# A change to a kernel

A Trainium2 kernel in Tile for eight cores. Each change is traced through the code before it is run; then its result is given, and at the end why.

## The inputs

From the reference program:

~~~python
kernel_name = 'mk_macaron_d1_jaxref_r8_b718cc'
~~~

The reference program's inputs, by name, type and shape, before any split over the cores:

~~~text
L0_attn_x: bfloat16 [8, 256, 128]
L0_attn_W_q: bfloat16 [128, 128]
L0_attn_W_k: bfloat16 [128, 128]
L0_attn_W_v: bfloat16 [128, 128]
L0_attn_W_o: bfloat16 [128, 128]
L0_ffn_gate_w: bfloat16 [8, 128]
L0_ffn_shared_gate: bfloat16 [256, 128]
L0_ffn_shared_up: bfloat16 [256, 128]
L0_ffn_shared_down: bfloat16 [128, 256]
L0_ffn_r_gate: bfloat16 [8, 256, 128]
L0_ffn_r_up: bfloat16 [8, 256, 128]
L0_ffn_r_down: bfloat16 [8, 128, 256]
~~~

## The kernel

This version passes the check below.

~~~python
import math
import numpy as np
import concourse.bass as bass
from concourse import mybir
from concourse.libnrt import ArmIdentity
from concourse.kernels.custom_comms.operand import get_peer_info
A = mybir.AluOpType
F = mybir.ActivationFunctionType
X = mybir.AxisListType.X
BF = mybir.dt.bfloat16
F16 = mybir.dt.float16
F32 = mybir.dt.float32
U32 = mybir.dt.uint32
H = 128
NE = 8
EPS = 1e-5
CAP = 64
NS = NE * CAP
SAFE = 70.0**2
GROUPS = [list(range(8))]
ET = mybir.EngineType
def input_shard_spec():
    return {"L0_attn_x": (("core_a", "core_b", "hbm"), None, None)}
def _tables():
    import ml_dtypes
    d = np.arange(H) % 8
    freq = np.exp(-math.log(10000.0) * (2.0 * (d // 2)) / 8.0)
    col = np.arange(256)
    pos = 2 * (col % 128) + col // 128
    ang = freq[:, None] * pos[None, :]
    c = np.cos(ang)
    s = np.sin(ang) * np.where(d % 2 == 0, -1.0, 1.0)[:, None]
    sc = 8.0**-0.25
    cs = np.stack([c * sc, c * sc, s * sc, s * sc], axis=1).reshape(H, 4 * 256)
    i = np.arange(H)
    jm = np.stack([i % 32 // 8 == j for j in range(4)], axis=1)
    slots = np.tile(CAP * np.arange(NE), (H, 2))
    experts = np.tile(np.arange(NE), (H, 1))
    id1 = np.concatenate([np.eye(H), jm, experts, slots], axis=1)
    swap = np.eye(H)[i ^ 1]
    block = i[:, None] // 8 == i[None, :] // 8
    before = i[:, None] < i[None, :]
    id2 = np.concatenate([before, block, swap], axis=1)
    return [t.astype(ml_dtypes.bfloat16) for t in (id1, id2, cs)]
class Ctx:
    pass
def kernel(tc, ins, outs):
    nc = tc.nc
    V, S, P, T = nc.vector, nc.scalar, nc.gpsimd, nc.tensor
    out = outs[0]
    id1_np, id2_np, cs_np = _tables()
    id1_d = nc.inline_tensor(id1_np, name="mk_const_id1")
    id2_d = nc.inline_tensor(id2_np, name="mk_const_id2")
    cb_d = nc.inline_tensor(cs_np, name="mk_const_cs")
    with (
        tc.sbuf_pool(name="w", bufs=1) as wp,
        tc.sbuf_pool(name="f1", bufs=1) as sp1,
        tc.sbuf_pool(name="at", bufs=1) as sp2,
        tc.sbuf_pool(name="f3", bufs=1) as sp3,
    ):
        pools = (sp1, sp2, sp3)
        k = Ctx()
        def wt(name, shape, dt=BF):
            return wp.tile(shape, dt, name=name)
        k.x = wt("x", [128, 2, H])
        id1 = wt("id1", [128, 156])
        id2 = wt("id2", [128, 384])
        cb = wt("cb", [128, 1024])
        cf = wt("cf", [128, 12], F32)
        gw = wt("gw", [8, H])
        sgn = wt("sgn", [128, 2, 128])
        sun = wt("sun", [128, 2, 128])
        sdn = wt("sdn", [128, 256])
        wn = wt("wn", [128, 4, 128])
        sgT = wt("sgT", [128, 1, 256])
        suT = wt("suT", [128, 1, 256])
        sdT = wt("sdT", [128, 2, 128])
        rgT = wt("rgT", [128, 1, 2048])
        ruT = wt("ruT", [128, 1, 2048])
        rdT = wt("rdT", [128, 2, 1024])
        wT = wt("wT", [128, 4, 128])
        xin = ins["L0_attn_x"][:, :, :].rearrange("b t h -> (b t) h")
        nc.sync.dma_start(out=k.x[:], in_=xin.rearrange("(p j) h -> p j h", j=2))
        def tr(t, ap, eng=nc.sync):
            eng.dma_start_transpose(out=t[:], in_=ap)
        nc.scalar.dma_start(out=id1[:], in_=id1_d[:, :])
        P.dma_start(out=gw[:], in_=ins["L0_ffn_gate_w"][:, :])
        nc.scalar.dma_start(out=sgn[:], in_=ins["L0_ffn_shared_gate"][:, :].rearrange("(p f) h -> p f h", f=2))
        nc.sync.dma_start(out=sun[:], in_=ins["L0_ffn_shared_up"][:, :].rearrange("(p f) h -> p f h", f=2))
        P.dma_start(out=id2[:], in_=id2_d[:, :])
        nc.sync.dma_start(out=sdn[:], in_=ins["L0_ffn_shared_down"][:, :])
        tr(ruT, ins["L0_ffn_r_up"][:, :, :].rearrange("e f h -> (e f) h"))
        tr(rgT, ins["L0_ffn_r_gate"][:, :, :].rearrange("e f h -> (e f) h"))
        tr(rdT, ins["L0_ffn_r_down"][:, :, :].rearrange("e h f -> (e h) f"))
        for i, w in enumerate("qkvo"):
            nc.sync.dma_start(out=wn[:, i], in_=ins["L0_attn_W_" + w][:, :])
        nc.sync.dma_start(out=cb[:], in_=cb_d[:, :])
        ident = id1[:, 0:128]
        slot0 = id1[:, 140:156]
        before = id2[:, 0:128]
        block = id2[:, 128:256]
        swap = id2[:, 256:384]
        ctab = cb[:, 0:512].rearrange("p (a t) -> p a t", a=2)
        stab = cb[:, 512:1024].rearrange("p (a t) -> p a t", a=2)
        jmask = cf[:, 0:4]
        experts = cf[:, 4:12]
        mh = wt("mh", [128, 2], F32)
        V.memset(mh[:], -0.5)
        mhalf = mh[:]
        wqT, wkT, wvT, woT = (wT[:, i] for i in range(4))
        every = wt("every", [128, 8, 256])
        junk = wt("junk", [128, 512])
        V.memset(junk[:], 0.0)
        preload = wt("preload", [128, 1], F32)
        S.activation(preload[:], junk[:, 0:1], F.Silu)
        ones = wt("ones", [128, 128])
        V.memset(ones[:], 1.0)
        vaug = wt("vaug", [128, 2, 16, 9])
        V.memset(vaug[:], 1.0)
        iota = wt("iota", [128, NS], F16)
        P.iota(iota[:], pattern=[[1, NS]], base=0, channel_multiplier=0, allow_small_or_imprecise_dtypes=True)
        gwT = wt("gwT", [128, 8])
        nsg = wt("nsg", [128, 8], F32)
        gwc = wt("gwc", [8, 128], F32)
        gws = wt("gws", [8, 1], F32)
        gwn = wt("gwn", [8, 2, 128])
        gwT2 = wt("gwT2", [128, 2, 8])
        wog = wt("wog", [128, 2, 8])
        wsw = wt("wsw", [128, 2, 128])
        m8b = wt("m8b", [128, 2, 8], F32)
        lgs = wt("lgs", [128, 2, 8], F32)
        ixb_ = wt("ixb_", [128, 2, 8], U32)
        def warm(dst, n, rhs=None):
            for _ in range(n):
                T.matmul(
                    dst, lhsT=junk[:, 0:128], rhs=junk[:] if rhs is None else rhs,
                    start=True, stop=True, skip_group_check=True,
                )
        def stats(sp, xt, n):
            st = sp.tile([128, 2, 6], F32, name=f"st{n}")
            mv = sp.tile([128, 2, 2], F32, name=f"mv{n}")
            rs = sp.tile([128, 2], F32, name=f"rs{n}")
            ve = sp.tile([128, 2], F32, name=f"ve{n}")
            for j in range(2):
                V.bn_stats(st[:, j], xt[:, j])
            for j in range(2):
                V.bn_aggr(mv[:, j], st[:, j])
            V.tensor_scalar(ve[:], mv[:, :, 1], EPS, None, A.add)
            P.tensor_tensor(rs[:], ve[:], mhalf, A.pow)
            return mv, rs
        def pick(lg, m8, ix):
            for j in range(2):
                V.max(m8[:, j], lg[:, j])
            for j in range(2):
                V.max_index(ix[:, j], m8[:, j], lg[:, j])
        def ffn(xt, n, out_dt, lgin=None):
            first = n == 1
            sp = pools[n - 1]
            with tc.psum_pool(name=f"fp{n}", bufs=1, reuse_waits="tile") as pp:
                def ps(name, tag, shape, dt=F32):
                    bufs = {"misc": 1, "gu": 4}.get(tag, 1)
                    return pp.tile(shape, dt, name=f"{name}{n}", tag=tag, bufs=bufs)
                def sb(name, shape, dt=BF):
                    return sp.tile(shape, dt, name=f"{name}{n}")
                accf = ps("warm", "acc", [128, 512])[:]
                if first:
                    m8, ix = sb("m8", [128, 2, 8], F32), sb("ix", [128, 2, 8], U32)
                    warm(accf, 5)
                    px = ps("px", "gu", [128, 2, 128], BF)
                    xT = sb("xT", [128, 2, 128])
                    for j in range(2):
                        T.transpose(px[:, j], xt[:, j], ident)
                    S.copy(xT[:], px[:])
                    pg = ps("pg", "misc", [128, 8], BF)
                    T.transpose(pg[:], gw[:], ident[0:8, 0:8])
                    warm(accf, 1)
                else:
                    m8, ix = m8b, ixb_
                mv, rs = stats(sp, xt, n)
                y = sb("y", [128, 2, H])
                for j in range(2):
                    P.tensor_scalar(y[:, j], xt[:, j], mv[:, j, 0:1], rs[:, j : j + 1], A.subtract, A.mult)
                if not first:
                    pick(lgin, m8, ix)
                if first:
                    V.tensor_copy(cf[:], id1[:, 128:140])
                    V.tensor_copy(gwT[:], pg[:])
                    center_gate()
                    lg = ps("lg", "gu", [128, 3, 8])
                    for j in range(2):
                        T.matmul(lg[:, j], lhsT=xT[:, j], rhs=gwT[:], start=True, stop=True)
                    T.matmul(lg[:, 2], lhsT=ones[:], rhs=gwT[:], start=True, stop=True)
                    p1 = ps("p1", "gu", [128, 6, 128], BF)
                    for f in range(2):
                        T.transpose(p1[:, f], sgn[:, f], ident)
                        T.transpose(p1[:, 2 + f], sun[:, f], ident)
                        T.transpose(p1[:, 4 + f], sdn[:].rearrange("p (c f) -> p f c", f=2)[:, f], ident)
                    warm(accf, 1)
                    S.copy(sgT[:, 0], p1[:, 0:2].rearrange("p a b -> p (a b)"))
                    S.copy(suT[:, 0], p1[:, 2:4].rearrange("p a b -> p (a b)"))
                    S.copy(sdT[:], p1[:, 4:6])
                    L = sb("L", [128, 2, 8], F32)
                    V.tensor_scalar(nsg[:], lg[:, 2], -1.0, None, A.mult)
                    for j in range(2):
                        V.scalar_tensor_tensor(L[:, j], nsg[:], mv[:, j, 0:1], lg[:, j], A.mult, A.add)
                    pick(L, m8, ix)
                oh = sb("oh", [128, 2, 8])
                sel = sb("sel", [128, 2, 8], F32)
                slot = sb("slot", [128, 2], F32)
                flag = sb("flag", [1, 1], mybir.dt.int32)
                z = sb("z", [128, 2], F32)
                th = sb("th", [128, 2], F32)
                rss = sb("rss", [128, 2], F32)
                D = sb("D", [128, 2, NS])
                ys = sb("ys", [128, 2, H])
                V.tensor_tensor(
                    oh[:], experts[:, None, :].broadcast_to([128, 2, 8]), ix[:, :, 0:1].broadcast_to([128, 2, 8]), A.is_equal
                )
                pos = ps("pos", "misc", [128, 3, 8])
                ohf = oh[:].rearrange("p j e -> p (j e)")
                posf = pos[:, 0:2].rearrange("p j e -> p (j e)")
                T.matmul(posf, lhsT=ident, rhs=slot0, start=True, stop=False, skip_group_check=True)
                T.matmul(posf, lhsT=before, rhs=ohf, start=False, stop=False, skip_group_check=True)
                T.matmul(pos[:, 1], lhsT=ones[:], rhs=oh[:, 0], start=False, stop=True, skip_group_check=True)
                for j in range(2):
                    T.matmul(pos[:, 2], lhsT=ones[:], rhs=oh[:, j], start=False, stop=(j == 1), skip_group_check=True)
                V.tensor_tensor(z[:], m8[:, :, 0], rs[:], A.mult)
                S.activation(th[:], z[:], F.Tanh, scale=0.5)
                warm(accf, 2)
                V.tensor_tensor(sel[:], oh[:], pos[:, 0:2], A.mult)
                V.tensor_reduce(flag[:], pos[0:1, 2], X, A.max)
                V.tensor_reduce(slot[:], sel[:], X, A.add)
                V.scalar_tensor_tensor(rss[:], th[:], 1.0, rs[:], A.add, A.mult)
                keep = sb("keep", [128, 1], F32)
                P.memset(keep[:], 1.0)
                dT = ps("dT", "acc", [128, 2, 4, 128], BF)
                Dt = sb("Dt", [128, 2, 4, 128])
                nb = sb("nb", [128, 1], F32)
                def flip(j):
                    for r in range(4):
                        T.transpose(dT[:, j, r], D[:, j, r * 128 : r * 128 + 128], ident)
                V.tensor_scalar(D[:, 0], iota[:], slot[:, 0:1], None, A.is_equal)
                V.scalar_tensor_tensor(nb[:], mv[:, 1, 0:1], -1.0, rss[:, 1:2], A.mult, A.mult)
                V.tensor_scalar(D[:, 1], iota[:], slot[:, 1:2], None, A.is_equal)
                V.tensor_scalar(ys[:, 0], xt[:, 0], mv[:, 0, 0:1], rss[:, 0:1], A.subtract, A.mult)
                S.activation(ys[:, 1], xt[:, 1], F.Identity, bias=nb[:], scale=rss[:, 1:2])
                rv = nc.values_load(flag[:], min_val=0, max_val=256)
                with tc.If(rv > CAP):
                    routed_exact(sb, ps, xt, ix, ys, keep)
                for j in range(2):
                    flip(j)
                pT = ps("pT", "misc", [128, 2, 128], BF)
                yT = sb("yT", [128, 2, 128])
                V.tensor_scalar(
                    Dt[:].rearrange("p a b c -> p (a b c)"), dT[:].rearrange("p a b c -> p (a b c)"), keep[:], None, A.mult
                )
                yTf = yT[:].rearrange("p j t -> p (j t)")
                xe = sb("xe", [128, NS])
                hf = NS // 2
                for q in range(2):
                    pe = ps(f"pe{q}", ("gs", "us")[q], [128, hf])
                    c = slice(q * hf, q * hf + hf)
                    for j in range(2):
                        T.matmul(pe[:], lhsT=ys[:, j], rhs=D[:, j, c], start=(j == 0), stop=(j == 1))
                    S.activation(xe[:, c], pe[:], F.Copy, scale=0.5)
                for j in range(2):
                    T.transpose(pT[:, j], y[:, j], ident)
                V.tensor_copy(yT[:], pT[:])
                ss = sb("ss", [128, 2, 256])
                hs = sb("hs", [128, 2, 256])
                h = sb("h", [128, 2, 2, hf])
                sg = sb("sg", [128, 2, 2, hf])
                ob = sb("ob", [128, 4, 128])
                def expand(t, w, q, f):
                    for i in range(4):
                        e = q * 4 + i
                        c = e * 256 + f * 128
                        T.matmul(
                            t[:, i * CAP : i * CAP + CAP], lhsT=w[:, 0, c : c + 128], rhs=xe[:, e * CAP : e * CAP + CAP],
                            start=True, stop=True,
                        )
                gs = ps("gs", "gs", [128, 2, 256])
                us = ps("us", "us", [128, 2, 256])
                def shared(t, w):
                    for f in range(2):
                        T.matmul(t[:, f], lhsT=w[:, 0, f * 128 : f * 128 + 128], rhs=yTf, start=True, stop=True)
                for q in range(2):
                    for f in range(2):
                        tags = ("acc", "misc") if (q, f) == (1, 0) else ("gu", "gu")
                        g = ps("g", tags[0], [128, hf])
                        u = ps("u", tags[1], [128, hf])
                        expand(g, rgT, q, f)
                        S.activation(sg[:, q, f], g[:], F.Silu)
                        expand(u, ruT, q, f)
                        V.tensor_tensor(h[:, q, f], sg[:, q, f], u[:], A.mult)
                        if (q, f) == (0, 1):
                            shared(gs, sgT)
                        elif (q, f) == (1, 0):
                            shared(us, suT)
                S.activation(ss[:], gs[:], F.Silu)
                for j in range(2):
                    c = slice(j * 128, j * 128 + 128)
                    V.tensor_tensor(hs[:, :, c], ss[:, :, c], us[:, :, c], A.mult)
                acc = [ps("acc0", "acc", [128, 128]), ps("acc1", "gs", [128, 128])]
                o = [ps(f"o{q}", "gu", [128, 2, 128]) for q in range(2)]
                def down(t, q, f):
                    for i in range(4):
                        e = q * 4 + i
                        b = (e % 2) * CAP
                        T.matmul(
                            t[b : b + CAP, i // 2], lhsT=h[:, q, f, i * CAP : i * CAP + CAP],
                            rhs=rdT[:, f, e * 128 : e * 128 + 128], start=(f == 0 and i < 2), stop=(f == 1),
                            tile_position=(0, b), skip_group_check=True,
                        )
                def scatter(j, q):
                    for r in range(2 * q, 2 * q + 2):
                        T.matmul(acc[j][:], lhsT=Dt[:, j, r], rhs=ob[:, r], start=(r == 0), stop=(r == 3))
                for q in range(2):
                    for f in range(2):
                        down(o[q], q, f)
                    S.copy(ob[:, 2 * q : 2 * q + 2], o[q][:])
                for j in range(2):
                    scatter(j, 0)
                for j in range(2):
                    for fs in range(2):
                        T.matmul(acc[j][:], lhsT=hs[:, fs, j * 128 : j * 128 + 128], rhs=sdT[:, fs], start=False, stop=False)
                for j in range(2):
                    scatter(j, 1)
                if first:
                    prep_late(ps)
                xo = wt(f"xo{n}", [128, 2, H], out_dt)
                for j in range(2):
                    V.scalar_tensor_tensor(xo[:, j], acc[j][:], 0.5, xt[:, j], A.mult, A.add)
            return xo
        def routed_exact(sb, ps, xt, ix, ys, keep):
            idf = sb("idf", [128, 2], F32)
            dg = sb("dg", [128, 2, 128])
            ixs = sb("ixs", [128, 256])
            yst = sb("yst", [128, 256])
            M = sb("M", [128, 256])
            xm = sb("xm", [128, 256])
            sg = sb("sgx", [128, 256])
            h = sb("hx", [128, 2, 256])
            V.memset(keep[:], 0.0)
            V.tensor_copy(idf[:], ix[:, :, 0])
            pt = ps("xt", "misc", [128, 2, 128], BF)
            pi = ps("xi", "gu", [128, 2, 128])
            gu = ps("xg", "gu", [128, 2, 256])
            for j in range(2):
                V.tensor_scalar(dg[:, j], ident, idf[:, j : j + 1], None, A.mult)
                T.transpose(pt[:, j], ys[:, j], ident)
                T.matmul(pi[:, j], lhsT=ones[:], rhs=dg[:, j], start=True, stop=True)
            V.tensor_scalar(yst[:], pt[:].rearrange("p j t -> p (j t)"), 0.5, None, A.mult)
            V.tensor_copy(ixs[:], pi[:].rearrange("p j t -> p (j t)"))
            with tc.For_i(0, NE) as e:
                V.tensor_scalar(M[:], ixs[:], experts[:, bass.ds(e, 1)], None, A.is_equal)
                V.tensor_tensor(xm[:], yst[:], M[:], A.mult)
                for f in range(2):
                    c = bass.ds(e * 256 + f * 128, 128)
                    T.matmul(gu[:, 0], lhsT=rgT[:, 0, c], rhs=xm[:], start=True, stop=True)
                    T.matmul(gu[:, 1], lhsT=ruT[:, 0, c], rhs=xm[:], start=True, stop=True)
                    S.activation(sg[:], gu[:, 0], F.Silu)
                    V.tensor_tensor(h[:, f], sg[:], gu[:, 1], A.mult)
                for j in range(2):
                    for f in range(2):
                        T.matmul(
                            pi[:, j], lhsT=h[:, f, j * 128 : j * 128 + 128], rhs=rdT[:, f, bass.ds(e * 128, 128)],
                            start=(f == 0), stop=(f == 1),
                        )
                    V.scalar_tensor_tensor(xt[:, j], pi[:, j], 0.5, xt[:, j], A.mult, A.add)
        late = {}
        def prep_late(ps):
            p2 = ps("p2", "gu", [128, 4, 128], BF)
            p3 = ps("p3", "gu", [128, 2, 128])
            pg = ps("pg2", "misc", [128, 2, 8], BF)
            for i in range(2):
                T.transpose(pg[:, i], gwn[:, i], ident[0:8, 0:8])
            S.copy(gwT2[:], pg[:])
            for i in range(4):
                T.transpose(p2[:, i], wn[:, i], ident)
            for i in range(2):
                T.matmul(p3[:, i], lhsT=wn[:, i], rhs=swap, start=True, stop=True)
            S.activation(preload[:], ones[:, 0:1], F.Exp)
            S.copy(wT[:], p2[:])
            S.copy(wsw[:], p3[:])
        def center_gate():
            V.tensor_reduce(gws[:], gw[:], X, A.add)
            P.tensor_scalar(gws[:], gws[:], 1.0 / H, None, A.mult)
            P.tensor_tensor(gwc[:], gw[:], gws[:].broadcast_to([8, 128]), A.subtract)
            P.tensor_copy(gwn[:, 0], gwc[:])
            P.tensor_tensor(gwn[:, 1], gwc[:], gwn[:, 0], A.subtract)
        def attn(xt):
            n = 2
            sp = pools[1]
            with tc.psum_pool(name="ap", bufs=1, reuse_waits="tile") as pp:
                def sb(name, shape, dt=BF):
                    return sp.tile(shape, dt, name=f"a_{name}")
                def ps(name, tag, shape, dt=F32):
                    return pp.tile(shape, dt, name=f"p_{name}", tag=tag, bufs={"s": 3, "m": 2}[tag])
                t1, t2, q, sq = (sb(nm, [128, 2, 256]) for nm in ("t1", "t2", "q", "sq"))
                km = sb("km", [128, 4, 256])
                E = sb("E", [128, 4, 4, 2, 256])
                a = sb("a", [128, 2, H])
                mv, rs = stats(sp, xt, n)
                P.memset(every[:], 0.0)
                junkp = ps("junk", "s", [128, 512])[:]
                pw = ps("wog", "m", [128, 8])
                for i in range(2):
                    T.matmul(pw[:], lhsT=wn[:, 3], rhs=gwT2[:, i], start=(i == 0), stop=(i == 1))
                warm(junkp, 6)
                xc = sb("xc", [128, 2, H])
                dg = sb("dg", [128, 2, 128])
                yT = sb("yT", [128, 2, 128])
                for j in range(2):
                    V.tensor_scalar(xc[:, j], xt[:, j], mv[:, j, 0:1], None, A.subtract)
                V.tensor_copy(wog[:, 0], pw[:])
                V.tensor_tensor(wog[:, 1], pw[:], wog[:, 0], A.subtract)
                for j in range(2):
                    V.tensor_scalar(dg[:, j], ident, rs[:, j : j + 1], None, A.mult)
                py = ps("yT", "m", [128, 2, 128])
                for j in range(2):
                    T.matmul(py[:, j], lhsT=xc[:, j], rhs=dg[:, j], start=True, stop=True)
                warm(junkp, 2)
                S.copy(yT[:], py[:])
                yTf = yT[:].rearrange("p j t -> p (j t)")
                for i, plain in ((1, wkT), (0, wqT)):
                    pb = ps(f"pb{i}", "s", [128, 256])
                    T.matmul(pb[:], lhsT=wsw[:, i], rhs=yTf, start=True, stop=True)
                    pa = ps(f"pa{i}", "s" if i else "m", [128, 256])
                    T.matmul(pa[:], lhsT=plain, rhs=yTf, start=True, stop=True)
                    V.tensor_tensor(t2[:, i], stab[:, i], pb[:], A.mult)
                    V.tensor_tensor(t1[:, i], ctab[:, i], pa[:], A.mult)
                    V.tensor_tensor(q[:, i], t1[:, i], t2[:, i], A.add)
                    if i:
                        S.activation(km[:, 0], q[:, 1], F.Copy, scale=jmask[:, 0:1])
                pv = ps("pv", "m", [128, 2, 128])
                for j in range(2):
                    T.matmul(pv[:, j], lhsT=yT[:, j], rhs=wvT, start=True, stop=True)
                P.tensor_tensor(sq[:], q[:], q[:], A.mult)
                for j in range(1, 4):
                    V.tensor_scalar(km[:, j], q[:, 1], jmask[:, j : j + 1], None, A.mult)
                V.tensor_copy(vaug[:, :, :, 0:8], pv[:].rearrange("p j (h d) -> p j h d", d=8))
                nm2 = sb("nm2", [128, 2], F32)
                safe = sb("safe", [128, 1])
                o = ps("o", "m", [128, 2, 16, 9])
                begun = [True]
                def scores(j, gp):
                    st = ps("st", "s", [128, 2, 2, 256])
                    for i in range(2):
                        for gg in range(2):
                            r = 32 * (2 * gp + gg)
                            T.matmul(
                                st[:, gg, i], lhsT=km[r : r + 32, j, i * 128 : i * 128 + 128],
                                rhs=q[r : r + 32, 0], start=True, stop=True, tile_position=(r, 0),
                            )
                    if (j, gp) == (3, 1):
                        for gg in range(2):
                            S.activation(E[:, j, 2 * gp + gg], st[:, gg], F.Exp)
                    else:
                        S.activation(E[:, j, 2 * gp : 2 * gp + 2], st[:], F.Exp)
                def values(j, gp):
                    for gg in range(2):
                        g = 2 * gp + gg
                        for lt in range(2):
                            for i in range(2):
                                T.matmul(
                                    o[:, lt, 4 * g + j], lhsT=E[:, j, g, i, lt * 128 : lt * 128 + 128],
                                    rhs=vaug[:, i, 4 * g + j], start=begun[0], stop=(i == 1), skip_group_check=True,
                                )
                                begun[0] = False
                units = [(j, gp) for j in range(4) for gp in range(2)]
                for u in range(2):
                    scores(*units[u])
                hi = sb("xhi", [128, 2, 128])
                lo = sb("xlo", [128, 2, 128])
                xT = sb("xT", [128, 4, 128])
                flag = sb("flag", [1, 1], mybir.dt.int32)
                for u in range(8):
                    if u + 2 < 8:
                        scores(*units[u + 2])
                    if u == 0:
                        V.tensor_copy(hi[:], xt[:])
                        V.tensor_tensor(lo[:], xt[:], hi[:], A.subtract)
                    if u == 2:
                        n2 = ps("n2", "m", [128, 2, 256])
                        T.matmul(
                            n2[:].rearrange("p a t -> p (a t)"), lhsT=block, rhs=sq[:].rearrange("p a t -> p (a t)"),
                            start=True, stop=True,
                        )
                        V.tensor_reduce(nm2[:], n2[:], X, A.max)
                        V.tensor_scalar(safe[:], nm2[:, 0:1], nm2[:, 1:2], SAFE, A.mult, A.is_le)
                    if u == 4:
                        pf = ps("flag", "m", [1, 1])
                        T.matmul(pf[:], lhsT=safe[:], rhs=ones[:, 0:1], start=True, stop=True)
                        V.tensor_scalar(flag[:], pf[:], 128.0, None, A.subtract)
                    if u == 3:
                        px = ps("px", "m", [128, 4, 128], BF)
                        for j in range(2):
                            T.transpose(px[:, j], hi[:, j], ident)
                            T.transpose(px[:, 2 + j], lo[:, j], ident)
                        V.tensor_copy(xT[:], px[:])
                    values(*units[u])
                lg = ps("lg", "m", [128, 2, 8])
                lgf = [True]
                def lmm(j, lhsT, rhs, stop=False):
                    T.matmul(lg[:, j], lhsT=lhsT, rhs=rhs, start=lgf[0], stop=stop, skip_group_check=True)
                    lgf[0] = False
                for j in range(2):
                    lmm(j, xT[:, j], gwT2[:, 0])
                    lmm(j, xT[:, j], gwT2[:, 1])
                    lmm(j, xT[:, 2 + j], gwT2[:, 0])
                ri = sb("ri", [128, 2, 16], F32)
                V.reciprocal(ri[:], o[:, :, :, 8])
                V.tensor_tensor(
                    a[:].rearrange("p j (h d) -> p j h d", d=8), o[:, :, :, 0:8],
                    ri[:, :, :, None].broadcast_to([128, 2, 16, 8]), A.mult,
                )
                rv = nc.values_load(flag[:], min_val=-128, max_val=0)
                with tc.If(rv < 0):
                    exact(sb, ps, q, a)
                S.activation(preload[:], junk[:, 0:1], F.Silu)
                junkp = ps("warm", "s", [128, 2, 256])[:].rearrange("p a b -> p (a b)")
                pT = ps("aT", "s", [128, 2, 128], BF)
                aT = sb("aT", [128, 2, 128])
                for j in range(2):
                    T.transpose(pT[:, j], a[:, j], ident)
                warm(junkp, 1)
                V.tensor_copy(aT[:], pT[:])
                po = ps("wo", "s", [128, 2, 128])
                for j in range(2):
                    T.matmul(po[:, j], lhsT=aT[:, j], rhs=woT, start=True, stop=True)
                for j in range(2):
                    lmm(j, aT[:, j], wog[:, 0])
                    lmm(j, aT[:, j], wog[:, 1], True)
                warm(junkp, 4)
                xo = wt("x2", [128, 2, H], F32)
                V.tensor_tensor(xo[:], xt[:], po[:], A.add)
                S.copy(lgs[:], lg[:])
            return xo
        def exact(sb, ps, q, a):
            kh = sb("xkh", [128, 256])
            o = sb("xo", [128, 2, 16, 9], F32)
            nm = sb("xnm", [128, 1], F32)
            pr = sb("xpr", [128, 2, 128])
            prT = sb("xprT", [128, 2, 128])
            ri = sb("xri", [128, 2, 16], F32)
            with tc.For_i(0, 16) as hd:
                V.tensor_tensor(kh[:], q[:, 1], block[:, bass.ds(hd * 8, 1)].broadcast_to([128, 256]), A.mult)
                for lt in range(2):
                    st = ps("xst", "s", [128, 256])
                    T.matmul(st[:], lhsT=q[:, 0, lt * 128 : lt * 128 + 128], rhs=kh[:], start=True, stop=True)
                    V.tensor_reduce(nm[:], st[:], X, A.max, negate=True)
                    S.activation(pr[:], st[:].rearrange("p (i t) -> p i t", i=2), F.Exp, bias=nm[:])
                    pt = ps("xpt", "s", [128, 2, 128], BF)
                    for i in range(2):
                        T.transpose(pt[:, i], pr[:, i], ident)
                    V.tensor_copy(prT[:], pt[:])
                    po = ps("xpo", "s", [128, 9])
                    for i in range(2):
                        T.matmul(
                            po[:], lhsT=prT[:, i], rhs=vaug[:, i, bass.ds(hd, 1), :].rearrange("p a d -> p (a d)"),
                            start=(i == 0), stop=(i == 1),
                        )
                    V.tensor_copy(o[:, lt, bass.ds(hd, 1), :].rearrange("p a d -> p (a d)"), po[:])
            V.reciprocal(ri[:], o[:, :, :, 8])
            V.tensor_tensor(
                a[:].rearrange("p j (h d) -> p j h d", d=8), o[:, :, :, 0:8],
                ri[:, :, :, None].broadcast_to([128, 2, 16, 8]), A.mult,
            )
        with tc.manual_schedule(engines={ET.PE, ET.Activation, ET.DVE, ET.Pool}):
            x1 = ffn(k.x, 1, F32)
            x2 = attn(x1)
            x3 = ffn(x2, 3, BF, lgs)
            gate = P.nop()
        tc.hold_ready_signals(GROUPS, gate.ins)
        with tc.collective(replica_groups=GROUPS, shared_outs=[every[:]], sems=1) as cc:
            (recv,) = cc.sems
            place = {ArmIdentity(i, n=128).logical: ArmIdentity(i, n=128).pa for i in range(128)}
            for arm in tc.SwitchCoreId([ET.Pool], n=128):
                rank = arm.logical % 8
                routes = [get_peer_info(place[arm.logical - rank + r], place[arm.logical - rank]) for r in range(8)]
                cc.remote_dma(
                    every[:, rank], x3[:].rearrange("p j h -> p (j h)"), remote_sem=recv,
                    pid=routes[rank].peer_pid, routing_id=routes[rank].peer_routing_id,
                    dma_engine_mask=routes[rank].peer_dma_mask,
                )
                if rank == 0:
                    cc.wait_inc(recv, sum(bin(t.peer_dma_mask).count("1") for t in routes), acquire=[every[:]])
        nc.sync.dma_start(out=out[:, :, :].rearrange("r (p j) h -> p r (j h)", j=2), in_=every[:])
~~~

## The check

Each version is built for the chip and then run in the instruction-level simulator with its race detector on. The run must end, and the outputs must be finite and agree with the reference within bounds. A version can fail by a data race, a semaphore race, a deadlock, NaN or inf, wrong values, a read of memory that it has not written, or a refusal by the build. The simulator fills memory that was never written with NaN and refuses most reads of bytes that still belong to an earlier tile. Tile gives a tile its slot at its first write; tiles of one tag take their slots in the order in which the code first writes them, while other ready work may be reordered; a deadlock over slots is found when the kernel is built.

## Change 1, to the kernel above

~~~diff
--- before.py
+++ after.py
@@ -130,12 +130,9 @@
         m8b = wt("m8b", [128, 2, 8], F32)
         lgs = wt("lgs", [128, 2, 8], F32)
         ixb_ = wt("ixb_", [128, 2, 8], U32)
-        def warm(dst, n, rhs=None):
+        def warm(dst, n, cols=512):
             for _ in range(n):
-                T.matmul(
-                    dst, lhsT=junk[:, 0:128], rhs=junk[:] if rhs is None else rhs,
-                    start=True, stop=True, skip_group_check=True,
-                )
+                T.matmul(dst[:, 0:cols], lhsT=junk[:, 0:128], rhs=junk[:, 0:cols], start=True, stop=True, skip_group_check=True)
         def stats(sp, xt, n):
             st = sp.tile([128, 2, 6], F32, name=f"st{n}")
             mv = sp.tile([128, 2, 2], F32, name=f"mv{n}")
@@ -226,7 +223,7 @@
                     T.matmul(pos[:, 2], lhsT=ones[:], rhs=oh[:, j], start=False, stop=(j == 1), skip_group_check=True)
                 V.tensor_tensor(z[:], m8[:, :, 0], rs[:], A.mult)
                 S.activation(th[:], z[:], F.Tanh, scale=0.5)
-                warm(accf, 2)
+                warm(accf, 2 if first else 3)
                 V.tensor_tensor(sel[:], oh[:], pos[:, 0:2], A.mult)
                 V.tensor_reduce(flag[:], pos[0:1, 2], X, A.max)
                 V.tensor_reduce(slot[:], sel[:], X, A.add)
@@ -295,7 +292,7 @@
                         V.tensor_tensor(h[:, q, f], sg[:, q, f], u[:], A.mult)
                         if (q, f) == (0, 1):
                             shared(gs, sgT)
-                        elif (q, f) == (1, 0):
+                        elif (q, f) == (1, 1):
                             shared(us, suT)
                 S.activation(ss[:], gs[:], F.Silu)
                 for j in range(2):
@@ -423,16 +420,25 @@
                 warm(junkp, 2)
                 S.copy(yT[:], py[:])
                 yTf = yT[:].rearrange("p j t -> p (j t)")
+                pa, pb = [None] * 2, [None] * 2
                 for i, plain in ((1, wkT), (0, wqT)):
-                    pb = ps(f"pb{i}", "s", [128, 256])
-                    T.matmul(pb[:], lhsT=wsw[:, i], rhs=yTf, start=True, stop=True)
-                    pa = ps(f"pa{i}", "s" if i else "m", [128, 256])
-                    T.matmul(pa[:], lhsT=plain, rhs=yTf, start=True, stop=True)
-                    V.tensor_tensor(t2[:, i], stab[:, i], pb[:], A.mult)
-                    V.tensor_tensor(t1[:, i], ctab[:, i], pa[:], A.mult)
+                    pb[i] = ps(f"pb{i}", "s", [128, 256])
+                    T.matmul(pb[i][:], lhsT=wsw[:, i], rhs=yTf, start=True, stop=True)
+                    pa[i] = ps(f"pa{i}", "s" if i else "m", [128, 256])
+                    T.matmul(pa[i][:], lhsT=plain, rhs=yTf, start=True, stop=True)
+                def rope1(i):
+                    V.tensor_tensor(t1[:, i], ctab[:, i], pa[i][:], A.mult)
+                def rope2(i):
+                    V.tensor_tensor(t2[:, i], stab[:, i], pb[i][:], A.mult)
+                def rope(i):
                     V.tensor_tensor(q[:, i], t1[:, i], t2[:, i], A.add)
-                    if i:
-                        S.activation(km[:, 0], q[:, 1], F.Copy, scale=jmask[:, 0:1])
+                rope2(1)
+                rope1(1)
+                rope2(0)
+                rope(1)
+                S.activation(km[:, 0], q[:, 1], F.Copy, scale=jmask[:, 0:1])
+                rope1(0)
+                rope(0)
                 pv = ps("pv", "m", [128, 2, 128])
                 for j in range(2):
                     T.matmul(pv[:, j], lhsT=yT[:, j], rhs=wvT, start=True, stop=True)
@@ -509,6 +515,8 @@
                     lmm(j, xT[:, j], gwT2[:, 0])
                     lmm(j, xT[:, j], gwT2[:, 1])
                     lmm(j, xT[:, 2 + j], gwT2[:, 0])
+                junkp = ps("warm", "s", [128, 512])[:]
+                warm(junkp, 5, 256)
                 ri = sb("ri", [128, 2, 16], F32)
                 V.reciprocal(ri[:], o[:, :, :, 8])
                 V.tensor_tensor(
@@ -519,22 +527,27 @@
                 with tc.If(rv < 0):
                     exact(sb, ps, q, a)
                 S.activation(preload[:], junk[:, 0:1], F.Silu)
-                junkp = ps("warm", "s", [128, 2, 256])[:].rearrange("p a b -> p (a b)")
-                pT = ps("aT", "s", [128, 2, 128], BF)
+                junkp = ps("warm2", "s", [128, 512])[:]
+                po2 = ps("wo", "s", [128, 2, 512])
+                po = [po2[:, j, 0:128] for j in range(2)]
                 aT = sb("aT", [128, 2, 128])
                 for j in range(2):
-                    T.transpose(pT[:, j], a[:, j], ident)
+                    pT = ps(f"aT{j}", ("s", "m")[j], [128, 128], BF)
+                    T.transpose(pT[:], a[:, j], ident)
+                    if j:
+                        S.copy(aT[:, j], pT[:])
+                    else:
+                        V.tensor_copy(aT[:, j], pT[:])
                 warm(junkp, 1)
-                V.tensor_copy(aT[:], pT[:])
-                po = ps("wo", "s", [128, 2, 128])
-                for j in range(2):
-                    T.matmul(po[:, j], lhsT=aT[:, j], rhs=woT, start=True, stop=True)
+                for j in range(2):
+                    T.matmul(po[j], lhsT=aT[:, j], rhs=woT, start=True, stop=True)
                 for j in range(2):
                     lmm(j, aT[:, j], wog[:, 0])
                     lmm(j, aT[:, j], wog[:, 1], True)
-                warm(junkp, 4)
+                warm(junkp, 7)
                 xo = wt("x2", [128, 2, H], F32)
-                V.tensor_tensor(xo[:], xt[:], po[:], A.add)
+                for j in range(2):
+                    V.tensor_tensor(xo[:, j], xt[:, j], po[j], A.add)
                 S.copy(lgs[:], lg[:])
             return xo
         def exact(sb, ps, q, a):
~~~

### Trace

1. The hunks, in order.
 - `warm` gets `cols`; it writes `dst[:, 0:cols]` from `junk[:, 0:cols]`.
 - `ffn`: `warm(accf, 2 if first else 3)`, tag "acc".
 - `ffn`: `shared(us, suT)` moves from (1, 0) to (1, 1), tag "us".
 - `attn`: the four rope matmuls go first (pb1, pa1, pb0 in tag "s", pa0 in "m"); the DVE work follows as `rope2`, `rope1`, `rope`.
 - `attn`: a new "warm" tile in "s" with five 256-column matmuls before the reciprocal.
 - `attn` tail: "warm2" and "wo" `[128, 2, 512]` in "s"; aT0 in "s", aT1 in "m"; the copies are split over DVE and ScalarE; `warm(junkp, 7)`; the residual add is done per j.

2. `warm`. The printed callers pass `accf` (`[128, 512]`) or a `junkp` of 512 columns, and none passes `rhs`. `junk` is `[128, 512]` and is zeroed by `V.memset(junk[:], 0.0)`. With cols=512 the output is 2048 B, one bank; with 256 it is 1024 B. Operands are bf16 from SBUF and the output is fp32 in PSUM, so each call is legal for TensorE.

3. Third warm matmul in ffn 3. Could it hit dT, which shares tag "acc" with bufs=1? In code order the warms come before the `flip` transposes, which make the first write of dT. They sit on the same engine, and dT takes the slot only after the last accessor of the warm tile. The Trainium skill's TensorE page says MATMULs start and complete in program order, so the additional one only adds time. Closed.

4. `shared(us, suT)` at (1, 1). Does anything read us sooner? The only reader is `V.tensor_tensor(hs[:, :, c], ss[:, :, c], us[:, :, c], A.mult)`, after the loops. us takes the bank of pe1, freed by `S.activation(xe[:, c], pe[:], F.Copy, scale=0.5)`, and that half of xe was already needed by the `expand` of (1, 0).
 The "gu" sequence with four slots: g00, u00, g01, u01, then (1, 0) in acc and misc, then g11 and u11 on the slots of g00 and u00. Those are released by the Silu and product of (0, 0), which depend on nothing later. o0 and o1 then use the slots of g01 and u01. No PE instruction waits on something queued behind it. acc1 takes "gs" after `S.activation(ss[:], gs[:], F.Silu)`, and gs is still written at (0, 1). Nothing is left waiting here.

5. PSUM total in attn. The largest "s" tile is `st` `[128, 2, 2, 256]`, 1024 fp32 = 4096 B = two banks; three buffers make six banks. The new "wo" `[128, 2, 512]` is also 4096 B. The largest "m" is 512 fp32, one bank, times two. The sum is 8 banks, as before, and therefore fits exactly.

6. Rope slots. Four tiles are written before any DVE product: is there a slot cycle? "s" holds `junk` until `warm(junkp, 2)`, which PE issues earlier. pb1 and pa1 take the two free slots, and pb0 takes junk's slot. pa0 in "m" takes pw's slot, released by the two `wog` instructions; those stand in DVE order before the rope work. py holds the other "m" slot until `S.copy(yT[:], py[:])`, which the rope matmuls need anyhow; pv takes it afterwards. No cycle.

7. Rope values. t2[1] and t1[1] are written before `rope(1)`; t2[0] precedes it as well, and t1[0] precedes `rope(0)`. Each DVE instruction has one PSUM input (pa or pb), the other being a table in SBUF. km[:, 0] reads q[:, 1] after `rope(1)`. `sq` on Pool comes after `rope(0)` and reads both halves. The first two `scores` need pb1 and pa1 released, and the third needs pb0 released; all are read before `rope(0)`, on which `scores` already depends through `q[r : r + 32, 0]`. Results are unchanged.

8. The new "warm" tile. Eight st tiles go before it in three slots. It needs the slot of an older st, whose Exp on ScalarE depends only on its own scores. PE therefore progresses. Could it clear bits of the open `lg` group? lg is in an "m" bank and warm is in an "s" bank; the skill's PSUM page has `first_mm` clearing only the 2 KiB bank that holds the output. lg's sums survive. No one reads warm, and its slot is released after the fifth matmul, so `exact` still has three "s" slots to use for xst, xpt and xpo.

9. Tail in "s". First writes in code order: aT0 (transpose), warm2 (`warm(junkp, 1)`), wo (`T.matmul(po[j], ...)`). The `tile()` calls for warm2 and wo come earlier, but the slot comes at the first write. That is three live tiles for three slots, with the earlier warm done. Seven later warms keep warm2, which needs no more room.

10. aT1 in "m": both "m" slots are taken by o and lg when `values` ends, and lg lives until `S.copy(lgs[:], lg[:])`. Does the transpose wait for ever? o's last reader is the `V.tensor_tensor` that writes `a`. That instruction precedes the transpose in data as well (`a[:, j]` is its input) and depends on no later PE work. o's slot is then free and aT1 takes it. `exact` touches neither "m" tile, since its `o` is in SBUF. The transpose clears bits only in its own bank, so lg's later `lmm` with start=False still add. This could have been a cycle if o were read or written again behind it, and no line does so.

11. The split copies. DVE reads aT0 in an "s" bank and ScalarE reads aT1 in an "m" bank: different banks, different halves of aT. Both transposes are whole 128-element bf16 rows, unit step, even count, so the two-slot write lands properly. aT[:, 0] and aT[:, 1] are both written before the `po[j]` and `lmm` matmuls that read them, under the same tile.

12. po halves. Column offsets 0 and 512 fp32 put them in separate banks, so DVE reading po[0] does not share a bank with PE writing po[1]. Each half is one start/stop group, so it overwrites. `xo[:, j]` covers both halves before ffn 3 reads x2. `lg` is copied to lgs on ScalarE, after the last `lmm`, by Tile's dependency.

13. Weighing. No step left a suspicion standing: buffers stay within 8 banks, every slot release precedes its next user without a cycle, and the arithmetic is the same apart from junk. The riskiest new access is the aT1 transpose into o's "m" bank, closed by the `V.tensor_tensor` that reads `o[:, :, :, 0:8]` and produces the very `a` being transposed. The forecast is a pass, with a small remaining risk in how the builder places releases around the `tc.If`.

Verdict before the run: it passes the check (chance of passing: 88 in 100).

### Result

The version passed the check.

## Why change 1 passed

A near version deadlocked:

~~~text
concourse.bass_interp.DeadlockException: Deadlock detected!
Tile p_xst_716 (needed by I-696, BassTileConditionalBlock from kernel.py::527) is waiting for a slot of tag 's' of pool 'ap' (bufs=3); only 1 of that tag's slots is held (by p_warm_673), but this control-flow block can't start until as many are free as its body uses.
If the tiles on a line above must be live at the same time, raise bufs= for their tag or give some of them another tag.
Core 0, ins I-742, InstActivation from kernel.py::529 deadlocked waiting for instruction I-696, BassTileConditionalBlock from kernel.py::527 to start in instruction I-742
[cut]
~~~

From that version to this one:

~~~diff
--- before.py
+++ after.py
@@ -528,5 +528,7 @@
                     exact(sb, ps, q, a)
                 S.activation(preload[:], junk[:, 0:1], F.Silu)
-                po = [ps(f"wo{j}", "s", [128, 128]) for j in range(2)]
+                junkp = ps("warm2", "s", [128, 512])[:]
+                po2 = ps("wo", "s", [128, 2, 512])
+                po = [po2[:, j, 0:128] for j in range(2)]
                 aT = sb("aT", [128, 2, 128])
                 for j in range(2):
@@ -539,5 +541,5 @@
                 warm(junkp, 1)
                 for j in range(2):
-                    T.matmul(po[j][:], lhsT=aT[:, j], rhs=woT, start=True, stop=True)
+                    T.matmul(po[j], lhsT=aT[:, j], rhs=woT, start=True, stop=True)
                 for j in range(2):
                     lmm(j, aT[:, j], wog[:, 0])
@@ -546,5 +548,5 @@
                 xo = wt("x2", [128, 2, H], F32)
                 for j in range(2):
-                    V.tensor_tensor(xo[:, j], xt[:, j], po[j][:], A.add)
+                    V.tensor_tensor(xo[:, j], xt[:, j], po[j], A.add)
                 S.copy(lgs[:], lg[:])
             return xo
~~~

The place most likely to break is the slot count at `with tc.If(rv < 0):`. The body, `exact`, writes "s" tiles `xst`, `xpt` and `xpo`, and `bufs={"s": 3, "m": 2}[tag]` gives that tag three slots. By the message, the block cannot start "until as many are free as its body uses". So no "s" tile may be live across it.

The change writes `warm(junkp, 5, 256)` before the If, into `ps("warm", "s", [128, 512])`. After the If, `warm(junkp, 1)` and `warm(junkp, 7)` follow. What keeps this right is `junkp = ps("warm2", "s", [128, 512])[:]`: it rebinds the name, so the first tile's last accessor is the fifth matmul before the block, and `warm2` is first written after it.

The near version lacks that line. Its later warms still wrote the first tile, which could be released only after instructions that come behind the block. The message names exactly this: `p_xst_716` waits, `p_warm_673` holds the one slot, and the block I-696 never starts; I-742, an activation, waits for it. The rule comes from the message and the slot count from the code. The kernel before the change created its "warm" tile only after the If.

On a chip. No chip run of this version is shown, and a pass in the simulator leaves that open.

The trace in hindsight. The forecast was right. Step 8 decided it: the first warm's slot "is released after the fifth matmul", which leaves `exact` three slots. It does not quote the rebinding to `warm2` that makes this so. Step 13 ranks the aT1 transpose as riskiest, while the near run broke at the warm tile.

One step is false. Step 7 says "Each DVE instruction has one PSUM input (pa or pb)"; the add in `rope`, `V.tensor_tensor(q[:, i], t1[:, i], t2[:, i], A.add)`, has none, both inputs being in SBUF. The conclusion stands. The pass settles step 13's doubt about releases around the `tc.If` for this build.

To carry over, when a change moves a scratch tile's first write ahead of a conditional block, find that tile's last accessor: if it comes after the block and its engine keeps the written order (as PE does here under `tc.manual_schedule`), the slot stays held while the block waits for as many free slots of the tag as its body uses.
